# A change to a kernel

A Trainium2 kernel in raw Bass. Each change is traced through the code before it is run; then its result is given, and at the end why.

## The inputs

From the reference program:

~~~python
kernel_name = 'mk_gnn_preln_d4_gnn_r16_18b6f2'
~~~

The reference program's inputs, by name, type and shape:

~~~text
x: float32 [3125, 128]
src: int32 [100000]
dst: int32 [100000]
edge_attr_16: float32 [100000, 16]
edge_type_8: int32 [100000]
edge_weight: float32 [100000]
L0_gnn_W: float32 [128, 128]
L0_gnn_att_src: float32 [8, 16]
L0_gnn_att_dst: float32 [8, 16]
L0_gnn_bias: float32 [128]
L0_gnn_gamma: float32 [128]
L0_gnn_beta: float32 [128]
L1_gnn_comp1: float32 [8, 8]
L1_gnn_V1: float32 [8, 128, 128]
L1_gnn_bias1: float32 [128]
L1_gnn_comp2: float32 [8, 8]
L1_gnn_V2: float32 [8, 128, 128]
L1_gnn_bias2: float32 [128]
L2_gnn_Wq: float32 [128, 512]
L2_gnn_bq: float32 [512]
L2_gnn_Wk: float32 [128, 512]
L2_gnn_bk: float32 [512]
L2_gnn_Wv: float32 [128, 512]
L2_gnn_bv: float32 [512]
L2_gnn_Wskip: float32 [128, 128]
L2_gnn_bskip: float32 [128]
L2_gnn_Wbeta: float32 [384]
L2_gnn_gn_weight: float32 [128]
L2_gnn_gn_bias: float32 [128]
L2_gnn_gn_mean_scale: float32 [128]
L3_gnn_ee_w1: float32 [16, 128]
L3_gnn_ee_b1: float32 [128]
L3_gnn_ee_g1: float32 [128]
L3_gnn_ee_bb1: float32 [128]
L3_gnn_ee_w2: float32 [128, 128]
L3_gnn_ee_b2: float32 [128]
L3_gnn_mlp_w1: float32 [128, 128]
L3_gnn_mlp_b1: float32 [128]
L3_gnn_mlp_g1: float32 [128]
L3_gnn_mlp_bb1: float32 [128]
L3_gnn_mlp_w2: float32 [128, 128]
L3_gnn_mlp_b2: float32 [128]
L3_gnn_mlp_g2: float32 [128]
L3_gnn_mlp_bb2: float32 [128]
~~~

## The kernel

This version passes the check below. Parts that the changes do not touch are left out, as marked.

~~~python
import functools
from contextlib import ExitStack
import concourse.bass as bass
from concourse import mybir
F32 = mybir.dt.float32
I32 = mybir.dt.int32
ALU = mybir.AluOpType
ACT = mybir.ActivationFunctionType
AX_X = mybir.AxisListType.X
P = 128
N = 3125
E = 100000
# ... lines 13 to 19 left out
K = 2 * SS
SETS = K // 8
NQ = 4
JB = 104
assert ST + NT - 1 <= SS and SS == 4 * JB and SETS % NQ == 0
# ... lines 25 to 39 left out
def build(nc, t, out):
    ctx = ExitStack()
    with ctx:
# ... lines 43 to 45 left out
        def sem(name):
            stage_sems.append(nc.alloc_semaphore(name=name))
            return stage_sems[-1]
# ... lines 49 to 64 left out
        drel = sb("drel", [P, K])
# ... lines 66 to 75 left out
        iota_row = sb("iota_row", [P, P])
# ... lines 77 to 79 left out
        PS = ctx.enter_context(nc.psum_tensor("PS", [P, 4096], F32))
# ... lines 81 to 105 left out
        def v3(ap, n=D):
            return ap.rearrange("p (t f) -> p t f", f=n)
        def bc_in(ap, n):
            return ap.unsqueeze(len(ap.shape)).to_broadcast(list(ap.shape) + [n])
        def bc_mid(ap, n):
            return ap.unsqueeze(1).to_broadcast([ap.shape[0], n, ap.shape[1]])
        def bcast_load(eng, dst, src):
            return eng.dma_start(dst, src.partition_broadcast(P))
        def load_tiles(eng, row, at, top):
            _, values = nc.values_load_multi_w_load_instructions(row[0:1, bass.ds(at, 4)], engines=[eng], min_val=0, max_val=top,
                skip_runtime_bounds_check_because="every tile number and step is clamped to this range on chip, where it is computed")
            return values
        def needed_groups(dve, row, done):
            dve.tensor_scalar(row, estep[:, 3::4], 2, None, ALU.arith_shift_right).then_inc(done, 1)
            dve.wait_ge(done, 1)
            dve.tensor_scalar(row, row, 1, None, ALU.add).then_inc(done, 1)
        def load_need(eng, row, s):
            return nc.values_load(row[0:1, s:s + 1], engines=[eng], min_val=1, max_val=GATHERS)
        class Chain:
            def __init__(self, name, eng):
                self.sem, self.n, self.eng = sem(name), 0, eng
            def __call__(self, ins):
# ... lines 128 to 133 stand in the diff
            return dram_ap[(NT - 1) * P:N, :]
        GROUPS = [(4 * g, min(4 * g + 4, NT)) for g in range(7)]
        def stage_norm(name, table=False, then=None, beside=None):
            s_cen, s_sq, s_var, s_std, s_h, s_t = (sem(name + x) for x in ("_cen", "_sq", "_var", "_std", "_h", "_t"))
            s_e, s_o, s_te, s_ix = (sem(name + x) for x in ("_e", "_o", "_te", "_ix"))
            N0 = 23000
            mu, var, std = A[:, N0:N0 + NT], A[:, N0 + 32:N0 + 32 + NT], A[:, N0 + 64:N0 + 64 + NT]
            sq, es = A[:, N0 + 128:N0 + 128 + NW], A[:, N0 + 128 + NW:N0 + 128 + 2 * NW]
            with nc.Block() as block:
                if table:
                    @block.sync
                    def _(sp):
                        sp.dma_start(es, edge_sum).then_inc(s_e, 16)
                        sp.dma_start(idx_last, t["src_t"]).then_inc(s_ix, 16)
                        rows = tab_h.rearrange("(t p) f -> p t f", p=P)
                        for g, (a, b) in enumerate(GROUPS):
                            sp.wait_ge(s_h, g + 1)
                            sp.dma_start(rows[:, a:b, :], v3(H[:, a * D:b * D])).then_inc(s_o, 16)
# ... lines 152 to 161 left out
                def _(dve):
# ... lines 163 to 165 left out
                    ch(dve.tensor_reduce(mu, v3(X[:]), AX_X, ALU.add))
                    ch(dve.tensor_scalar(mu, mu, 1.0 / D, None, ALU.mult))
                    for a, b in GROUPS:
                        dve.tensor_tensor(v3(H[:, a * D:b * D]), v3(X[:, a * D:b * D]), bc_in(mu[:, a:b], D),
                                          ALU.subtract).then_inc(s_cen, 1)
                    for g, (a, b) in enumerate(GROUPS):
                        dve.wait_ge(s_sq, g + 1)
                        ins = dve.tensor_reduce(var[:, a:b], v3(sq[:, a * D:b * D]), AX_X, ALU.add)
# ... lines 174 to 179 left out
                    for a, b in GROUPS:
                        ins = dve.scalar_tensor_tensor(v3(H[:, a * D:b * D]), v3(H[:, a * D:b * D]), 0.0,
                                                       bc_in(std[:, a:b], D), ALU.max, ALU.mult)
# ... lines 183 to 229 left out
        def node_sum(pe, src, dst, s_in, s_out):
            for g, (first, last) in enumerate(GROUPS):
                pe.wait_ge(s_in, g + 1)
                for a in range(first, last):
                    ins = nc.tensor.matmul(dst, (lastmask if a == NT - 1 else ones)[:], src[:, a * D:(a + 1) * D],
                                           start=(a == 0), stop=(a == NT - 1))
            ins.then_inc(s_out, 1)
        def stage_begin():
            s_x, s_row, s_zero = sem("s_x"), sem("s_row"), sem("s_zero")
            s_iota, s_const, s_key, s_keyb = sem("s_iota"), sem("s_const"), sem("s_key"), sem("s_keyb")
# ... lines 240 to 268 left out
            with nc.Block() as block:
                @block.sync
                def _(sp):
                    sp.dma_start(last_i, t["dst"][:, SUPER - 1:SUPER].rearrange("s o -> o s"),
                                 allow_slow_non_contiguous=True).then_inc(s_row, 16)
                    sp.wait_ge(s_zero, 1)
                    sp.dma_start(v3(X[:, 0:(NT - 1) * D]), node_view(t["x"], True)).then_inc(s_x, 16)
# ... lines 276 to 300 left out
                def _(pool):
# ... lines 302 to 304 left out
                    nc.gpsimd.iota(j_i, [[JB, 4]], base=0, channel_multiplier=1).then_inc(s_iota, 1)
                    pool.wait_ge(s_const, 1)
                    nc.gpsimd.affine_select(out=ident[:], in_=ones[:], compare_op=ALU.is_equal, fill=0.0, base=0,
# ... lines 308 to 311 left out
                    for n, name in enumerate(("dst", "src", "weight")):
# ... lines 313 to 319 left out
                    nc.gpsimd.tensor_tensor(v3(dsts), tab[:, :, 0:D], bc_mid(adb, NT), ALU.mult).then_inc(s_ad, 1)
                @block.scalar
                def _(act):
# ... lines 323 to 330 left out
                    for g, (a, b) in enumerate(GROUPS):
                        act.wait_ge(s_mm, g + 1)
                        nc.scalar.copy(tab[:, a:b, 0:D], v3(PS[:, a * D:b * D])).then_inc(s_ev, 1)
                    act.wait_ge(s_ev, 7)
                    nc.scalar.copy(v3(X[:]), tab[:, :, 0:D])
                @block.vector
                def _(dve):
# ... lines 338 to 340 left out
                    dve.wait_ge(s_iota, 1)
                    dve.tensor_copy(iota_row[:], iota_i)
# ... lines 343 to 345 left out
                    ch(dve.tensor_scalar(node, iota_row[:, 0:NT], float(P), pidx[:, 0:1], ALU.mult, ALU.add))
                    dve.tensor_scalar(away, node, -1.0, None, ALU.mult)
                    dve.wait_ge(s_row, 16)
# ... lines 349 to 365 left out
                    ch(dve.tensor_reduce(mu, v3(X[:]), AX_X, ALU.add))
                    ch(dve.tensor_scalar(mu, mu, 1.0 / D, None, ALU.mult))
                    for a, b in GROUPS:
                        dve.tensor_tensor(v3(H[:, a * D:b * D]), v3(X[:, a * D:b * D]), bc_in(mu[:, a:b], D),
                                          ALU.subtract).then_inc(s_cen, 1)
                    for g, (a, b) in enumerate(GROUPS):
                        dve.wait_ge(s_sq, g + 1)
                        ins = dve.tensor_reduce(lvar[:, a:b], v3(sq[:, a * D:b * D]), AX_X, ALU.add)
# ... lines 374 to 377 left out
                    for a, b in GROUPS:
                        dve.scalar_tensor_tensor(v3(H[:, a * D:b * D]), v3(H[:, a * D:b * D]), 0.0,
                                                 bc_in(std[:, a:b], D), ALU.max, ALU.mult).then_inc(s_h, 1)
# ... lines 381 to 390 left out
                    ch(dve.tensor_tensor(v3(srcs), tab[:, :, 0:D], bc_mid(asb, NT), ALU.mult))
                    dve.tensor_reduce(tab[:, :, D:D + 8], srcs.rearrange("p (t h c) -> p t h c", t=NT, c=16), AX_X,
                                      ALU.add).then_inc(s_st, 1)
                    for i, dst in enumerate((drel, idx_src, wgt)):
                        for g in range(2):
                            dve.wait_ge(s_tp, 2 * i + g + 1)
                            bank = (2 * i + g) * 512
                            o = dst[:].rearrange("p (j g) -> p g j", g=2)[:, g, :]
# ... lines 399 to 410 left out
                    pe.wait_ge(s_slot, 1)
                    for i, src in enumerate((sl[0], sl[1], raw[2])):
                        for g in range(2):
                            pe.wait_ge(s_ev, min(2 * i + g + 1, 7))
                            for b in range(4):
                                o = (2 * i + g) * 512 + b * JB
                                ins = nc.tensor.transpose(PS[:, o:o + JB],
                                                          src[0:JB, b * SUPER + g * P:b * SUPER + (g + 1) * P],
                                                          ident[0:JB, 0:JB])
                            ins.then_inc(s_tp, 1)
            return ad
        QUERY_M = att[:, 5128:5640], att[:, 5640:5644], att[:, 5644:5648], att[0:4, 5648:5649]
        EDGE_W = [A[:, 30104 + D * i:30104 + D * (i + 1)] for i in range(3)]
# ... lines 424 to 429 stand in the diff
            o += RG * 1024
            Y = [A[:, o + 8 * WY * i:o + 8 * WY * (i + 1)].rearrange("p (k f) -> p k f", f=WY) for i in range(2)]
            o += 16 * WY
            GE = A[:, o:o + NQ * 1024]
            assert o + NQ * 1024 <= 29000
            M, MW = ([att[:, 2048 * j + 1024 * i:2048 * j + 1024 * (i + 1)] for i in range(2)] for j in range(2))
            pos, need = HT[0:1, 0:SS].bitcast(I32), HT[0:1, SS:SS + SETS].bitcast(I32)
            turns = PlainTurns("s2_pl", plain, 1560)
            full = plain.full
            stage_sems.extend(full)
            landed = sem("s2_landed")
            attr_full = [sem(f"s2_at{q}") for q in range(NQ)]
            m_done, w_done, sum_done, add_done, z_done, r_done, s_ones, s_pos, s_ew = (
                sem("s2_" + x) for x in ("m", "w", "s", "a", "z", "r", "one", "pos", "ew"))
            with nc.Block() as block:
                @block.sync
                def _(sp):
# ... lines 447 to 451 left out
                    for s in range(SETS):
# ... lines 453 to 463 left out
                def _(pool):
                    pool.sem_inc(landed, plain.GROUPS)
                    for g in range(plain.GROUPS, GROUPS_N):
                        if g >= RG:
                            pool.wait_ge(sum_done, 4 * (g - RG + 7))
# ... lines 469 to 481 left out
                def _(act):
                    ahead.scalar(act)
                    turns.scalar(act)
                    ahead.scalar_last(act)
                    for s in range(SETS):
                        act.wait_ge(z_done, s + 1)
                        if s >= 2:
                            act.wait_ge(sum_done, 4 * (s - 1))
# ... lines 490 to 494 left out
                        act.wait_ge(m_done, s + 1)
                        for k in range(8):
                            ins = nc.scalar.activation(MW[s % 2][:, k * P:(k + 1) * P], M[s % 2][:, k * P:(k + 1) * P],
# ... lines 498 to 500 left out
                def _(pe):
# ... lines 502 to 512 left out
                        ins.then_inc(z_done, 1)
                    ahead.tensor(pe)
                    turns.tensor(pe)
                    ahead.tensor_last(pe)
                    features(0)
                    pe.wait_ge(s_pos, 3)
                    pe.wait_ge(turns.s_row, plain.BLOCKS)
                    for s in range(SETS):
                        if s + 1 < SETS:
                            features(s + 1)
                        at = load_tiles(mybir.EngineType.PE, pos, s * 4, 4 * RG - 1)
                        groups = load_need(mybir.EngineType.PE, need, s)
                        pe.wait_ge(r_done, s + 1)
                        pe.wait_ge(w_done, s + 1)
                        pe.wait_ge(landed, groups)
                        if s == 0:
                            pe.wait_ge(ahead.s_b7e, 4)
                        for u, e in enumerate(at):
                            if s:
                                pe.wait_ge(add_done, 2 * (4 * s + u - 3))
                            b = u * 512
                            for g in range(2):
                                k = 2 * u + g
                                nc.tensor.matmul(PS[:, b:b + D], MW[s % 2][:, k * P:(k + 1) * P],
                                                 G[:, bass.ds(e * (2 * D) + g * D, D)], start=(g == 0), stop=(g == 1))
                            for g in range(2):
                                k = 2 * u + g
                                ins = nc.tensor.matmul(PS[:, b + D:b + W], M[s % 2][:, k * P:(k + 1) * P],
                                                       Y[s % 2][:, k, :], start=(g == 0), stop=(g == 1))
                            ins.then_inc(sum_done, 1)
                @block.vector
                def _(dve):
                    ch = Chain("s2_c", dve)
                    turns.masks(dve)
                    ch(dve.memset(GE[0:32, :], 1.0))
                    for y in Y:
                        ch(dve.memset(y[:, :, D:WY], 1.0))
                    dve.sem_inc(s_ones, 1)
                    needed_groups(dve, need, s_pos)
                    dve.tensor_scalar(pos, estep[:], 4 * RG - 1, None, ALU.bitwise_and).then_inc(s_pos, 1)
                    ch(dve.memset(ACC, 0.0))
# ... lines 554 to 570 stand in the diff
                        tiles = load_tiles(mybir.EngineType.DVE, ntile, s * 4, NT - 1)
# ... lines 572 to 577 stand in the diff
                                a = ACC[:, bass.ds(n * W + lo, hi - lo)]
                                dve.tensor_tensor(a, a, PS[:, u * 512 + lo:u * 512 + hi], ALU.add).then_inc(add_done, 1)
            return ACC
        def stage_gat(ad, aside):
            LAG, RG = 8, 12
            CH = SETS // 4
# ... lines 584 to 589 stand in the diff
            MT = [A[:, o + 2048 + 1024 * i:o + 3072 + 1024 * i] for i in range(2)]
            M = [A[:, o + 4096 + 1024 * i:o + 5120 + 1024 * i] for i in range(2)]
            ACC = A[:, o + 6144:o + 6144 + NT * W]
            o += 6144 + NT * W
            assert o <= 24576
            Y = [att[:, 1088 * i:1088 * (i + 1)].rearrange("p (k h c) -> p k h c", k=8, h=8) for i in range(2)]
            E = [HT[:, 2560 + 256 * i:2816 + 256 * i] for i in range(2)]
            EX = [att[:, 2560 + 256 * i:2816 + 256 * i] for i in range(2)]
            XS, SC, DX = (att[:, 3072 + 256 * i:3328 + 256 * i] for i in range(3))
            RST = att[:, 3840:4097]
            KEY = [att[:, 4104 + 128 * i:4232 + 128 * i] for i in range(2)]
            FM, LM = att[:, 4360:4488], att[:, 4488:4616]
            pq, f8 = att[:, 4616:4620], att[:, 4624:4632]
            e1 = [att[:, 4640 + 64 * i:4704 + 64 * i] for i in range(2)]
# ... lines 604 to 608 left out
            OH, BD = att[0:2, o:o + 128], att[0:2, o + 128:o + 136]
            mx, dd, fx = (att[0:2, o + 136 + 4 * i:o + 140 + 4 * i] for i in range(3))
            delta = att[0:2, o + 148:o + 150]
            r0 = att[0:2, o + 152:o + 152 + CH]
            assert o + 200 <= 6080
            NS, QUADS = 4, SETS // 8
            SEL = [H[:, 512 * i:512 * (i + 1)] for i in range(NS)]
            SRC = [H[:, 2048 + 512 * i:2560 + 512 * i] for i in range(2)]
            ROWS_T, WS = att[:, 6080:6592], idx_b[:, 0:P].bitcast(F32)
            BANK = PS[:, 2048:2560]
            quad_src = src_rows.rearrange("(m u v) e -> m u v e", u=4, v=8)
            s_src = [sem(f"f_src{q}") for q in range(2)]
            dist_done, sel_act, sel_dve, pick_done, rows_done, turned, freed, made, s_ws, s_keep = (
# ... lines 622 to 627 stand in the diff
            (mt_done, s_ab, mm_done, read_done, e_done, t1_done, x_done, mask_done, f_done, t2_done, r_done, d_ready,
             fx_done, pq_ready, t3_done, p_done, d_done, t4_done, ex_done, scale_done, m_done, y_done, sum_done,
             add_done, copy_done, s_row, w_done) = (sem("f_" + x) for x in (
                 "mt", "ab", "mm", "rd", "e", "t1", "x", "mask", "f", "t2", "r", "dr", "fx", "pr", "t3", "p", "d", "t4",
                 "ex", "sc", "m", "y", "sum", "add", "cp", "row", "w"))
            rows = drel_rows.rearrange("j e -> (j e)").unsqueeze(0)
            slots = key_rows.rearrange("j (g e) -> (j g) e", g=2)
            def picked(s):
                return s >= 8 and s % 2 == 1
            def landed_count(s):
                return sum(112 if picked(v) else 128 for v in range(s % RG, s + 1, RG))
            def chunks(s):
                q, v = s // 8 + 1, s % 8
                return [(q, c) for c in range(min(4 * v, NT), min(4 * v + 4, NT))] if q < QUADS else []
            def act_chunks(s):
                return [NA * (q - 1) + ACT_TILES.index(c) for q, c in chunks(s) if c in ACT_TILES] if s < SETS else []
            def flag(c):
                return kf[:, 32 * c:32 * c + 1]
            def step_of(s):
                return (s // 4 - 1, s % 4) if 4 <= s < SETS + 4 else (None, None)
            with nc.Block() as block:
                @block.sync
                def _(sp):
# ... lines 651 to 663 left out
                    sp.dma_start(kf, slots[:, 0:1].rearrange("c o -> o c").to_broadcast([2, K]),
                                 allow_slow_non_contiguous=True).then_inc(s_row, 16)
                    sp.dma_start(kl, slots[:, P - 1:P].rearrange("c o -> o c").to_broadcast([2, K]),
                                 allow_slow_non_contiguous=True).then_inc(s_row, 16)
                    sp.dma_start(r0, drel_rows.rearrange("(c j) e -> c (j e)", j=16)[:, 0:1].rearrange("c o -> o c")
                                 .to_broadcast([2, CH]), allow_slow_non_contiguous=True).then_inc(s_row, 16)
                    load_key(0)
                    load_key(1)
                    sp.dma_start(tab_h.rearrange("(t p) f -> p t f", p=P), v3(H[:])).then_inc(s_keep, 16)
# ... lines 673 to 676 left out
                    for s in range(2, SETS):
# ... lines 678 to 690 left out
                    sp.dma_start(v3(X[:, 0:(NT - 1) * D]), node_view(t["x"], True)).then_inc(s_keep, 16)
                    sp.dma_start(X[0:NLAST, (NT - 1) * D:NW], node_view(t["x"], False)).then_inc(s_keep, 16)
                    sp.dma_start(v3(H[:]), tab_h.rearrange("(t p) f -> p t f", p=P)).then_inc(s_keep, 16)
                    sp.wait_ge(s_keep, 64)
                @block.gpsimd
                def _(pool):
                    for s in range(SETS):
# ... lines 698 to 706 left out
                def _(act):
                    def onehots(s):
                        act.wait_ge(s_db[s % 2], 16 * (s // 2 + 1))
                        if s >= 2:
                            act.wait_ge(mm_done, s - 1)
                        nc.scalar.activation(MT[s % 2], DB[s % 2], ACT.Abs, bias=pidx[:, 0:1], scale=-1.0
                                             ).then_inc(s_ab, 1)
                        act.wait_ge(s_ab, s + 1)
                        nc.scalar.activation(MT[s % 2], MT[s % 2], ACT.Relu, bias=ones[:, 0:1], scale=-1.0
                                             ).then_inc(mt_done, 1)
                    def copy_weights(s):
                        act.wait_ge(ex_done, s // 4 + 1)
                        if s >= 2:
                            act.wait_ge(sum_done, 4 * (s - 1))
# ... lines 721 to 750 left out
                    onehots(0)
                    for s in range(SETS + LAG):
                        if s + 1 < SETS:
                            onehots(s + 1)
                        if s >= LAG:
                            copy_weights(s - LAG)
                        if s % 8 == 7 and s < SETS - 8:
                            rows_out(s // 8 + 1)
                        c, b = step_of(s)
                        if b == 0:
                            act.wait_ge(t1_done, c + 1)
                            if c:
                                act.wait_ge(d_done, c)
                            nc.scalar.copy(XS, B7[:, 128:384]).then_inc(x_done, 1)
                        elif b == 2:
                            act.wait_ge(d_ready, c + 1)
# ... lines 767 to 772 stand in the diff
                            if c >= 2:
                                act.wait_ge(copy_done, 4 * (c - 1))
                            nc.scalar.activation(EX[c % 2], B7[:, 128:384], ACT.Exp).then_inc(ex_done, 1)
                        mine = act_chunks(s)
                        for n, j in enumerate(mine):
                            if n == 0:
                                distance(j)
                            if n + 1 < len(mine):
                                distance(mine[n + 1])
                            select(j)
                        if s % 8 == 7 and s < SETS - 8:
                            rows_back(s // 8 + 1)
                        if s + 2 < SETS and picked(s + 2):
                            row_in(s + 2)
                @block.vector
# ... lines 788 to 793 stand in the diff
                        ch(dve.memset(cont[:, 0:1], -BIG))
                        ch(dve.tensor_tensor(cont[:, 1:K], kf[:, 1:K], kl[:, 0:K - 1], ALU.not_equal))
                        ch(dve.tensor_scalar(cont[:, 1:K], cont[:, 1:K], -BIG, None, ALU.mult))
                        ch(dve.tensor_tensor(kl, kf, kl, ALU.not_equal))
                        ch(dve.tensor_scalar(kl, kl, -BIG, None, ALU.mult))
                        ch(dve.tensor_tensor(back[:, 0:K - 1], cont[:, 1:K], kl[:, 0:K - 1], ALU.add))
                        ch(dve.memset(back.rearrange("p (c j) -> p c j", j=32)[:, :, 31:32], -BIG))
                        ch(dve.tensor_tensor(link, cont, kl, ALU.add))
                        ch(dve.tensor_scalar(kf, cont, -1.0, None, ALU.is_ge))
                        dve.memset(RST[:, 0:1], -BIG)
                        dve.memset(RST[:, 128:129], -BIG)
                        dve.memset(RST[:, 256:257], -BIG)
                        dve.memset(T33, -BIG)
                        dve.memset(R33, -BIG)
# ... lines 808 to 810 left out
                    def masks(c):
# ... lines 812 to 814 left out
                        ch(dve.tensor_tensor(r, bc_mid(k[:, 1:P], 2), bc_mid(k[:, 0:P - 1], 2), ALU.not_equal))
# ... lines 816 to 824 left out
                    def chain(c):
# ... lines 826 to 829 left out
                        dve.tensor_copy(l3[:, :, 1:33], bc_mid(link[:, sl], 4))
                        dve.tensor_copy(b3, bc_mid(back[:, sl], 4))
                        dve.tensor_scalar(OH, iota_row[0:2, :], r0[:, c:c + 1], None, ALU.is_equal)
# ... lines 833 to 838 left out
                        ch(dve.tensor_tensor(p3, r3[:, :, 0:32], bc_mid(cont[:, sl], 4), ALU.add))
                        dve.tensor_tensor(q3[:, :, 0:31], rb3[:, :, 1:32], bc_mid(cont[:, 32 * c + 1:32 * c + 32], 4),
# ... lines 841 to 844 left out
                        dve.scalar_tensor_tensor(BD.rearrange("p (g h) -> p g h", g=2), bc_mid(fx, 2), -1.0,
                                                 bc_in(delta, 4), ALU.add, ALU.mult).then_inc(pq_ready, 1)
# ... lines 847 to 859 left out
                    def rescale(c):
                        n = dve.value_load(ntile[0:1, 16 * c:16 * c + 1], min_val=0, max_val=NT - 1)
                        a = ACC[:, bass.ds(n * W, W)].rearrange("p (h c) -> p h c", c=17)
                        dve.wait_ge(add_done, 16 * c + 1)
                        ch(dve.scalar_tensor_tensor(a, bc_in(f8, 17), 1.0, a, ALU.add, ALU.mult))
                    def add_up(s):
                        if s % 4 == 0:
                            rescale(s // 4)
                        tiles = load_tiles(mybir.EngineType.DVE, ntile, s * 4, NT - 1)
                        for u, n in enumerate(tiles):
                            ss = 4 * s + u
                            dve.wait_ge(sum_done, ss + 1)
                            dve.wait_ge(add_done, ss + 1)
                            a, b = ACC[:, bass.ds(n * W, W)], (ss % RS) * 512
                            dve.tensor_tensor(a, a, PS[:, b:b + W], ALU.add).then_inc(add_done, 1)
# ... lines 875 to 886 stand in the diff
                        dve.tensor_tensor(Y[s % 2][:, :, :, 0:16],
                                          g[:, :, 0:D].rearrange("p k (h c) -> p k h c", h=8), bc_in(w, 16), ALU.mult
                                          ).then_inc(y_done, 1)
                    def select(q, c):
                        i = NT * (q - 1) + c
                        if c == DVE_TILES[0]:
                            dve.wait_ge(s_src[q % 2], 16 * ((q + 1) // 2))
                        if i >= NS:
                            dve.wait_ge(pick_done, i - NS + 1)
                        dve.tensor_scalar(SEL[i % NS], SRC[q % 2], node[:, c:c + 1], None, ALU.is_equal
                                          ).then_inc(sel_dve, 1)
                    def scores(s):
                        c, q = s // 4, s % 4
# ... lines 900 to 921 left out
                    for s in range(SETS + LAG + 1):
# ... lines 923 to 927 left out
                        if LAG <= s < SETS + LAG:
# ... lines 929 to 931 left out
                        if s < SETS:
# ... lines 933 to 939 left out
                def _(pe):
# ... lines 941 to 952 left out
                    def softmax_step(s):
                        c, b = step_of(s)
                        if s < SETS:
# ... lines 956 to 980 left out
                    def sums(s, half):
                        for u in range(2 * half, 2 * half + 2):
# ... lines 983 to 986 left out
                            for g in range(2):
                                k = 2 * u + g
                                ins = nc.tensor.matmul(PS[:, b:b + W], M[s % 2][:, k * P:(k + 1) * P],
                                                       Y[s % 2][:, k, :, :].rearrange("p h c -> p (h c)"),
                                                       start=(g == 0), stop=(g == 1))
                            ins.then_inc(sum_done, 1)
# ... lines 993 to 1007 left out
                    for s in range(SETS + LAG):
                        if s < SETS:
                            score_products(s)
                        if s >= SETS and step_of(s)[1] is not None:
# ... lines 1012 to 1016 left out
                        if s < SETS and step_of(s)[1] is not None:
                            softmax_step(s)
                        if s >= LAG:
                            sums(s - LAG, 1)
                        if s < SETS:
                            for q, c in chunks(s):
                                pick(q, c)
                            if s % 8 == 7 and s // 8 + 1 < QUADS:
                                turn(s // 8 + 1)
            return ACC
        def stage_sum(name, table, bias, aside, plan, plain):
            RG, RM, GROUPS_N = plain.RG, 4, -(-ST // 4)
            G = A[:, 0:RG * 1024]
            M = [att[:, 1024 * i:1024 * (i + 1)] for i in range(RM)]
            pos = HT[0:1, 2368:2368 + SS].bitcast(I32)
            first = A[:, 30208:30720]
# ... lines 1033 to 1039 stand in the diff
                    sp.dma_start(v3(first), bias.unsqueeze(0).unsqueeze(0).to_broadcast([P, 4, D])).then_inc(s_first, 16)
                    aside.loads(sp)
                    aside.stores(sp)
                @block.scalar
                def _(act):
                    turns.scalar(act)
                    aside.scalar(act)
                    plan.scalar(act)
                @block.gpsimd
                def _(pool):
                    for g in range(plain.GROUPS, GROUPS_N):
                        if g >= RG:
                            pool.wait_ge(sum_done, g - RG + 7)
                        for c in range(8 * g, min(8 * g + 8, 2 * ST)):
                            o = (c % (8 * RG)) * D
                            pool.indirect_dma_start(
                                out=G[:, o:o + D], out_offset=None, in_=table,
                                in_offset=bass.IndirectOffsetOnAxis(ap=idx_row[:, c:c + 1], axis=0)
                            ).then_inc(full[g % RG], 16)
                @block.vector
                def _(dve):
                    parts = aside.vector(dve)
                    parts.update(plan.vector(dve))
                    dve.tensor_scalar(pos, estep[:], 4 * RG - 1, None, ALU.bitwise_and).then_inc(s_pos, 1)
                    turns.masks(dve)
                    for s in range(SETS):
                        if s in parts:
                            parts[s]()
                        if s == RM:
                            turns.vector(dve)
# ... lines 1070 to 1078 stand in the diff
                def _(pe):
                    parts = aside.tensor(pe)
                    turns.tensor(pe)
                    pe.wait_ge(s_first, 16)
                    for b in range(7):
                        nc.tensor.matmul(PS[:, b * 512:(b + 1) * 512], ident[:], first, start=True, stop=True)
                    pe.wait_ge(s_pos, 1)
                    for s in range(SETS):
                        if s in parts:
                            parts[s]()
                        tiles = load_tiles(mybir.EngineType.PE, ntile, s * 4, NT - 1)
                        at = load_tiles(mybir.EngineType.PE, pos, s * 4, 4 * RG - 1)
                        pe.wait_ge(m_done, s + 1)
                        if s < plain.GROUPS:
                            pe.wait_ge(turns.s_row, 8 * (s + 1))
                        elif s < GROUPS_N:
                            pe.wait_ge(full[s % RG], 128 * (s // RG) + 16 * min(8, 2 * ST - 8 * s))
                        for u, (n, e) in enumerate(zip(tiles, at)):
                            acc = PS[:, bass.ds(n * D, D)]
                            for g in range(2):
                                k = 2 * u + g
                                ins = nc.tensor.matmul(acc, M[s % RM][:, k * P:(k + 1) * P],
                                                       G[:, bass.ds(e * (2 * D) + g * D, D)],
                                                       start=False, stop=True, skip_group_check=True)
                        ins.then_inc(sum_done, 1)
        def stage_last_sum(name, table):
            RG, RM, NS, GROUPS_N, QUADS = 16, 4, 8, -(-ST // 4), ST // 16
# ... lines 1106 to 1115 left out
            M = [att[:, 1024 * i:1024 * (i + 1)] for i in range(RM)]
# ... lines 1117 to 1120 left out
            s_pos = sem(name + "_pos")
            m_done, sum_done, s_zero = sem(name + "_m"), sem(name + "_s"), sem(name + "_z")
# ... lines 1123 to 1129 left out
            with nc.Block() as block:
# ... lines 1131 to 1140 left out
                def _(pool):
                    for g in range(GROUPS_N):
                        if g >= RG:
                            pool.wait_ge(sum_done, g - RG + 7)
# ... lines 1145 to 1151 left out
                def _(act):
# ... lines 1153 to 1170 left out
                    def rows_in(q):
                        act.wait_ge(turn_done, q + 1)
                        if 4 * q >= RG:
                            act.wait_ge(sum_done, 4 * q + 3 - RG + 7)
                        o = (4 * q % RG) * 1024
                        nc.scalar.copy(G[:, o:o + 4096].rearrange("p (g k) -> p g k", g=4)[:, :, 7 * D:8 * D], v3(BANK)
# ... lines 1177 to 1188 left out
                def _(dve):
                    dve.memset(zeros, 0.0).then_inc(s_zero, 1)
                    dve.tensor_scalar(pos, estep[:], 4 * RG - 1, None, ALU.bitwise_and).then_inc(s_pos, 1)
                    def select(q, c):
# ... lines 1193 to 1197 left out
                        dve.tensor_scalar(SEL[i % NS], SRC[q % 2], node[:, c:c + 1], None, ALU.is_equal
# ... lines 1199 to 1201 left out
                    for s in range(SETS):
# ... lines 1203 to 1205 left out
                        m = M[s % RM]
                        if s >= RM:
                            dve.wait_ge(sum_done, s - RM + 1)
                        for k in range(8):
                            ins = dve.tensor_scalar(m[:, k * P:(k + 1) * P], iota_row[:],
                                                    drel[:, s * 8 + k:s * 8 + k + 1], None, ALU.is_equal)
                        ins.then_inc(m_done, 1)
                @block.tensor
                def _(pe):
# ... lines 1215 to 1235 left out
                    pe.wait_ge(s_pos, 1)
                    for s in range(SETS):
# ... lines 1238 to 1243 left out
                        pe.wait_ge(m_done, s + 1)
# ... lines 1245 to 1248 left out
                        for u, (n, e) in enumerate(zip(tiles, at)):
                            acc = PS[:, bass.ds(n * D, D)]
                            for g in range(2):
                                k = 2 * u + g
                                ins = nc.tensor.matmul(acc, M[s % RM][:, k * P:(k + 1) * P],
                                                       G[:, bass.ds(e * (2 * D) + g * D, D)],
                                                       start=False, stop=True, skip_group_check=True)
                        ins.then_inc(sum_done, 1)
        def bn_vector(dve, ch, Z, gamma, beta, v, mean_scale=None, by_group=None):
# ... lines 1258 to 1263 left out
            for a, b in GROUPS:
                dve.tensor_tensor(v3(Z[:, a * D:b * D]), v3(Z[:, a * D:b * D]), bc_mid(mean, b - a), ALU.subtract
# ... lines 1266 to 1272 left out
            ch(dve.tensor_tensor(v3(Z), v3(Z), bc_mid(std, NT), ALU.mult))
            if by_group is None:
                ch(dve.tensor_tensor(v3(Z), v3(Z), bc_mid(beta, NT), ALU.add))
                return
            for a, b in GROUPS:
                z = v3(Z[:, a * D:b * D])
                dve.tensor_tensor(z, z, bc_mid(beta, b - a), ALU.add).then_inc(by_group, 1)
# ... lines 1280 to 1292 left out
        def stage_gat_end(ACC):
# ... lines 1294 to 1300 left out
            with nc.Block() as block:
# ... lines 1302 to 1307 left out
                def _(dve):
# ... lines 1309 to 1312 left out
                    ch(dve.tensor_tensor(Z.rearrange("p (t h c) -> p t h c", t=NT, c=16),
                                         a4[:, :, :, 0:16], bc_in(r3, 16),
                                         ALU.mult))
                    dve.wait_ge(s_w, 48)
                    for a, b in GROUPS:
                        z = v3(Z[:, a * D:b * D])
                        dve.tensor_tensor(z, z, bc_mid(bias, b - a), ALU.add).then_inc(bn[0], 1)
# ... lines 1320 to 1329 left out
        class PlainRows:
            RG = 16
            def __init__(self, name, wr, groups, base, load):
                self.GROUPS, self.BLOCKS, self.base, self.load = groups, 8 * groups, base, load
                self.full = [lasting_sem(f"{name}_g{q}") for q in range(self.RG)]
                self.wr = wr
                self.idx = small[:, 128:128 + self.BLOCKS].bitcast(I32)
                self.typ = small[:, 160:160 + self.BLOCKS]
                self.s_ix, self.s_tab = sem(name + "_ix"), sem(name + "_tab")
            def loads(self, sp):
                if self.load:
                    sp.dma_start(self.idx, t["src_t"][:, 0:self.BLOCKS]).then_inc(self.s_ix, 16)
            def store(self, sp, s_h):
                sp.wait_ge(s_h, 7)
                sp.dma_start(tab_x.rearrange("(t p) f -> p t f", p=P), v3(H[:])).then_inc(self.s_tab, 16)
            def gpsimd(self, pool):
# ... lines 1346 to 1348 left out
                for c in range(self.BLOCKS):
# ... lines 1350 to 1353 left out
        class PlainTurns:
            def __init__(self, name, plain, at):
                self.plain = plain
                self.s_mask, self.s_turn, self.s_xt, self.s_z, self.s_t, self.s_ta, self.s_half, self.s_row = (
                    sem(name + x) for x in ("_mask", "_turn", "_xt", "_z", "_t", "_ta", "_half", "_row"))
                o = at
                self.mask = HT[:, o:o + 8 * plain.BLOCKS]
# ... lines 1361 to 1365 left out
            def tensor(self, pe):
                n = self.plain.BLOCKS
# ... lines 1368 to 1387 left out
            def scalar(self, act):
                n = self.plain.BLOCKS
# ... lines 1390 to 1397 left out
                for b in range(n):
                    if b + 1 < n:
                        turned(b + 1)
                    if b % 2:
                        act.wait_ge(self.s_z, b + 1)
                        if b >= 3:
                            act.wait_ge(self.s_row, b - 1)
# ... lines 1405 to 1408 left out
            def masks(self, dve):
                m3 = self.mask.rearrange("p (b r) -> p b r", r=R_REL)
                dve.tensor_tensor(m3, bc_in(self.plain.typ, R_REL), bc_mid(iota_row[:, 0:R_REL], self.plain.BLOCKS),
                                  ALU.is_equal).then_inc(self.s_mask, 1)
            def vector(self, dve):
                dve.wait_ge(self.s_mask, 1)
                for b in range(self.plain.BLOCKS):
# ... lines 1416 to 1418 left out
                    else:
                        dve.wait_ge(self.s_z, b + 1)
                        m = bc_in(self.mask[:, R_REL * b:R_REL * (b + 1)], D)
                        dve.tensor_tensor(v3(w), v3(PS[:, 0:1024]), m, ALU.mult).then_inc(self.s_t, 1)
# ... lines 1423 to 1427 left out
                    dve.tensor_tensor(self.row(b), w[:, 0:D], w[:, D:2 * D], ALU.add).then_inc(self.s_row, 1)
        class RelRows:
# ... lines 1430 to 1436 left out
            def vector(self, dve):
                dve.wait_ge(self.s_ix, 32)
                if self.plain:
                    dve.tensor_copy(self.plain.typ, self.typ[:, 0:self.plain.BLOCKS])
# ... lines 1441 to 1528 left out
        class EdgeSum:
            def __init__(self, name, ACC):
                self.s_t, self.s_te, self.s_mm, self.s_out, self.s_x, self.s_b, self.s_s = (
                    sem(name + x) for x in ("_t", "_te", "_mm", "_out", "_x", "_b", "_s"))
# ... lines 1533 to 1537 left out
            def vector(self, dve):
                dve.tensor_copy(self.degree, self.a3[:, :, 2 * D]).then_inc(self.s_b, 1)
                dve.tensor_tensor(v3(X[:]), self.a3[:, :, 0:D], v3(X[:]), ALU.add).then_inc(self.s_x, 1)
# ... lines 1541 to 1643 left out
        class Queries:
# ... lines 1645 to 1658 left out
            def sync(self, sp, s_h):
                sp.dma_start(npair, pair_n.rearrange("c p -> (c p)").unsqueeze(0)).then_inc(self.s_np, 16)
                sp.wait_ge(s_h, 7)
                sp.dma_start(tab_x.rearrange("(t p) f -> p t f", p=P), v3(H[:])).then_inc(self.s_tab, 16)
# ... lines 1663 to 1733 left out
        def stage_attention(pairs):
# ... lines 1735 to 1764 left out
            (s_nf, s_ct, s_hot, s_cp, s_cpe, s_one, s_nb, turn_done, xt_done, score_done, mask_done, t_done, d_done,
             p_done, f_done, back_done, pb_done, sum_done, acc_done) = (sem("a_" + x) for x in (
# ... lines 1767 to 1769 left out
            with nc.Block() as block:
# ... lines 1771 to 1789 left out
                def _(pool):
                    for g in range(pairs.AHEAD, NG):
                        if g >= RG:
                            pool.wait_ge(sum_done, 2 * (g - RG + 1))
                        pairs.gather(pool, g)
                @block.tensor
                def _(pe):
# ... lines 1797 to 1828 left out
                    def sums(g):
# ... lines 1830 to 1833 left out
                        for v in range(2):
# ... lines 1835 to 1840 left out
                            ins.then_inc(sum_done, 1)
# ... lines 1842 to 1851 left out
                def _(act):
# ... lines 1853 to 1862 left out
                    def move_back(g):
                        act.wait_ge(back_done, g + 1)
                        if g >= 2:
                            act.wait_ge(sum_done, 2 * (g - 1))
# ... lines 1867 to 1891 left out
                def _(dve):
# ... lines 1893 to 1904 left out
                    dve.tensor_scalar(hot, nf[0:TN, :], pidx[0:TN, 0:1], None, ALU.is_equal).then_inc(s_hot, 1)
# ... lines 1906 to 1937 left out
                    def add_up(g, u, n):
                        if u == 0:
                            dve.wait_ge(f_done, g + 1)
                        if u % 2 == 0:
                            dve.wait_ge(sum_done, 2 * g + u // 2 + 1)
# ... lines 1943 to 1958 left out
        def stage_transformer_end(ACC):
# ... lines 1960 to 1979 left out
            with nc.Block() as block:
# ... lines 1981 to 2050 left out
                def _(dve):
# ... lines 2052 to 2057 left out
                    def normalise(g):
                        lo, hi = GROUPS[g]
                        z = a4[:, 4 * lo:4 * hi, 0:D]
                        dve.tensor_tensor(z, z, bc_in(rd[:, 4 * lo:4 * hi], D), ALU.mult).then_inc(s_zn, 1)
# ... lines 2062 to 2091 left out
                    ch(dve.tensor_tensor(v3(SK), v3(SK), bc_in(sg, D), ALU.mult))
# ... lines 2093 to 2103 left out
        class PairPlan:
# ... lines 2105 to 2114 left out
            def scalar(self, act):
                act.dma_start(self.last, t["dst"].rearrange("s (g e) -> (s g) e", g=2)[:, P - 1:P]
# ... lines 2117 to 2127 left out
            def vector(self, dve):
# ... lines 2129 to 2137 left out
                def counts():
                    dve.wait_ge(self.s_kb, 32)
                    ch(dve.tensor_scalar(self.jf, iota_row[0:PB, 0:PC], float(PB), pidx[0:PB, 0:1], ALU.mult, ALU.add))
# ... lines 2141 to 2151 left out
        class PairRows:
# ... lines 2153 to 2157 left out
            def gpsimd(self, pool):
                for name, raw in (("dst", self.di), ("src", self.si)):
# ... lines 2160 to 2164 left out
            def vector(self, dve):
# ... lines 2166 to 2168 left out
                dve.tensor_tensor(d3, i3, bc_in(pair_base[0:PB, :], P), ALU.subtract).then_inc(self.s_d, 1)
# ... lines 2170 to 2214 left out
        class EdgeStatistics:
            def __init__(self):
                (self.s_ld, self.s_cs, self.s_m, self.s_cen, self.s_gm, self.s_g, self.s_r, self.s_rc, self.s_t, self.s_tw, self.s_v,
                 self.s_var, self.s_std, self.s_row, self.s_row2) = (
# ... lines 2219 to 2239 left out
            def stores(self, sp):
                sp.wait_ge(self.s_row, 1)
# ... lines 2242 to 2274 left out
            def vector(self, dve):
                ch = Chain("e_c", dve)
                mean, std, row, cov = self.mean, self.std, self.row, self.cov
                def masks():
                    ch(dve.tensor_copy(self.ri, iota_row[:]))
# ... lines 2280 to 2283 left out
                    ch(dve.tensor_tensor(self.selm, self.qf[:, 0:16], self.rf[:, 0:16], ALU.is_equal))
# ... lines 2285 to 2288 left out
                    ch(dve.tensor_tensor(self.bm, self.pf, self.rf, ALU.is_equal))
# ... lines 2290 to 2293 left out
                def centre():
# ... lines 2295 to 2299 left out
                    dve.tensor_tensor(a3, a3, bc_mid(mean[0:EP, :], EQ), ALU.subtract).then_inc(self.s_cen, 1)
                def fold():
# ... lines 2302 to 2318 left out
                    dve.tensor_tensor(row, row, self.bb1[0:1, :], ALU.add).then_inc(self.s_row, 1)
                return {18: masks, 20: column_parts, 23: centre, 37: fold}
        def stage_mlp(Z):
# ... lines 2322 to 2334 left out
            with nc.Block() as block:
                @block.sync
                def _(sp):
# ... lines 2338 to 2343 left out
                    for i in range(3):
                        sp.wait_ge(s_out, 2 * i + 2)
                        sp.dma_start(rows[:, 8 * i:8 * i + 8, :], v3(Z[:, 8 * i * D:8 * (i + 1) * D])).then_inc(s_st, 16)
# ... lines 2347 to 2414 left out
        plain = PlainRows("p1", A[:, 29184:30208], 4, 0, True)
# ... lines 2416 to 2419 left out
        plain = PlainRows("p2", PLAIN_W, 3, PLAIN_AT, False)
# ... lines 2421 to 2438 left out
def kernel(x, src, dst, edge_attr_16, edge_type_8, edge_weight, **weights):
# ... lines 2440 to 2449 left out
    arrays["dst"] = rows(dst, NP)
# ... lines 2451 to 2471 left out
~~~

## The check

Each version is built for the chip and then run in the instruction-level simulator with its race detector on. The run must end, and the outputs must be finite and agree with the reference within bounds. A version can fail by a data race, a semaphore race, a deadlock, NaN or inf, wrong values, a read of memory that it has not written, or a refusal by the build. The simulator fills memory that was never written with NaN and refuses most reads of bytes that still belong to an earlier tile. The race detector takes semaphore waits and drains, with what follows from them, as order. Queue order serves between TensorE's matmuls and transposes, except in the row-tile case below; on another engine it does not order a compute instruction's write after an earlier compute instruction's read, whatever the distance. It also counts as data races, when nothing orders them, two engines on one PSUM bank and 32-partition quadrant, reads included; two matmuls from different row tiles of one tiling mode into one bank and quadrant; and two Pool instructions in which different Q7 cores both read or both write the same 16 partitions, the cores being counted from each operand's start partition. A wait on an engine's compute instruction covers its earlier compute instructions. Most reads of SBUF or PSUM bytes last written under another tensor's name are refused, padding included.

## Change 1, to the kernel above

~~~diff
--- before.py
+++ after.py
@@ -128,6 +128,8 @@
                 self.n += 1
                 ins.then_inc(self.sem, 1)
                 self.eng.wait_ge(self.sem, self.n)
+        def onehot_set(dve, dst, iota_ps, s):
+            return dve.tensor_tensor(v3(dst), bc_mid(iota_ps, 8), bc_in(drel[:, 8 * s:8 * s + 8], P), ALU.is_equal)
         def node_view(dram_ap, full):
             if full:
                 return dram_ap[0:(NT - 1) * P, :].rearrange("(t p) f -> p t f", p=P)
@@ -424,6 +426,7 @@
         PLAIN_AT, PLAIN_W = 6432, A[:, 29000:30024]
         def stage_edges(table, edge_w, ahead, plain):
             RG, GROUPS_N, W, WY = plain.RG, -(-ST // 4), 2 * D + 1, D + 1
+            IOTA = PS[:, 3 * 512 + 384:4 * 512]
             ACC = A[:, 0:NT * W]
             o = PLAIN_AT
             G = A[:, o:o + RG * 1024]
@@ -554,17 +557,12 @@
                     ahead.vector(dve)
                     turns.vector(dve)
                     def onehots(s):
-                        if s >= 2:
-                            dve.wait_ge(sum_done, 4 * (s - 1))
-                        for k in range(8):
-                            c = 8 * s + k
-                            ins = dve.tensor_scalar(M[s % 2][:, k * P:(k + 1) * P], iota_row[:], drel[:, c:c + 1], None,
-                                                    ALU.is_equal)
-                        ins.then_inc(m_done, 1)
+                        onehot_set(dve, M[s % 2], IOTA, s).then_inc(m_done, 1)
+                    dve.wait_ge(turns.s_row, plain.BLOCKS)
+                    ch(dve.tensor_copy(IOTA, iota_row[:]))
                     onehots(0)
+                    onehots(1)
                     for s in range(SETS):
-                        if s + 1 < SETS:
-                            onehots(s + 1)
                         if s == 24:
                             dve.wait_ge(s_ew, 48)
                             dve.tensor_tensor(v3(X[:]), v3(X[:]), bc_mid(EDGE_W[2], NT), ALU.add)
@@ -572,6 +570,8 @@
                         for u, n in enumerate(tiles):
                             ss = 4 * s + u
                             dve.wait_ge(sum_done, ss + 1)
+                            if u == 3 and s + 2 < SETS:
+                                onehots(s + 2)
                             for v, (lo, hi) in enumerate(((0, W // 2), (W // 2, W))):
                                 if ss or v:
                                     dve.wait_ge(add_done, 2 * ss + v)
@@ -584,6 +584,7 @@
             RS, W = 4, 136
             B7 = PS[:, 3584:4096]
             EXP = [PS[:, 2560 + 512 * i:2816 + 512 * i] for i in range(2)]
+            IOTA = [PS[:, 2816 + 512 * i:2944 + 512 * i] for i in range(2)]
             G = A[:, 256:256 + RG * 1088]
             o = 256 + RG * 1088
             DB = [A[:, o + 1024 * i:o + 1024 * (i + 1)] for i in range(2)]
@@ -622,6 +623,7 @@
                 sem("f_" + x) for x in ("dist", "sela", "seld", "pick", "rows", "turned", "freed", "made", "ws", "keep"))
             kf, kl, cont = (HT[0:2, K * i:K * (i + 1)] for i in range(3))
             link, back = A[0:2, 28800:28800 + K], A[0:2, 29632:29632 + K]
+            s_iota = sem("f_iota")
             full = [sem(f"f_g{q}") for q in range(RG)]
             s_db = [sem(f"f_db{q}") for q in range(2)]
             s_kd = [sem(f"f_kd{q}") for q in range(2)]
@@ -767,6 +769,8 @@
                             nc.scalar.activation(fx, dd, ACT.Exp, scale=flag(c)).then_inc(fx_done, 1)
                         elif b == 3:
                             act.wait_ge(t4_done, c + 1)
+                            if c == 0:
+                                act.wait_ge(s_iota, 1)
                             if c >= 2:
                                 act.wait_ge(y_done, 4 * (c - 1))
                             nc.scalar.activation(EXP[c % 2], B7[:, 128:384], ACT.Exp).then_inc(w_done, 1)
@@ -788,6 +792,10 @@
                 def _(dve):
                     ch = Chain("f_c", dve)
                     relation = aside.vector(dve)
+                    for a in IOTA:
+                        ins = dve.tensor_copy(a, iota_row[:])
+                    ins.then_inc(s_iota, 1)
+                    dve.wait_ge(s_iota, 1)
                     dve.memset(ACC, 0.0).then_inc(add_done, 1)
                     def flags():
                         dve.wait_ge(s_row, 48)
@@ -875,12 +883,9 @@
                     def weigh(s):
                         if s >= 2:
                             dve.wait_ge(sum_done, 4 * (s - 1))
-                        for k in range(8):
-                            ins = dve.tensor_scalar(M[s % 2][:, k * P:(k + 1) * P], iota_row[:],
-                                                    drel[:, 8 * s + k:8 * s + k + 1], None, ALU.is_equal)
-                        ins.then_inc(m_done, 1)
                         c, q = s // 4, s % 4
                         dve.wait_ge(w_done, c + 1)
+                        onehot_set(dve, M[s % 2], IOTA[c % 2], s).then_inc(m_done, 1)
                         dve.wait_ge(full[s % RG], landed_count(s))
                         w = EXP[c % 2].rearrange("p (h j) -> p j h", j=32)[:, 8 * q:8 * q + 8, :]
                         g = G[:, (s % RG) * 1088:(s % RG + 1) * 1088].rearrange("p (k f) -> p k f", f=136)
@@ -1033,7 +1038,8 @@
             turns = PlainTurns(name + "_pl", plain, 0)
             full = plain.full
             stage_sems.extend(full)
-            s_first, s_pos, m_done, sum_done = (sem(name + x) for x in ("_first", "_pos", "_m", "_s"))
+            s_first, s_pos, m_done, sum_done, s_iota = (sem(name + x) for x in ("_first", "_pos", "_m", "_s", "_iota"))
+            IOTA = PS[:, 3584:3712]
             with nc.Block() as block:
                 @block.sync
                 def _(sp):
@@ -1070,9 +1076,12 @@
                         m = M[s % RM]
                         if s >= RM:
                             dve.wait_ge(sum_done, s - RM + 1)
+                        if s == 40:
+                            dve.tensor_copy(IOTA, iota_row[:]).then_inc(s_iota, 1)
+                            dve.wait_ge(s_iota, 1)
                         for k in range(8):
                             c = s * 8 + k
-                            ins = dve.tensor_scalar(m[:, k * P:(k + 1) * P], iota_row[:], drel[:, c:c + 1],
+                            ins = dve.tensor_scalar(m[:, k * P:(k + 1) * P], IOTA if s >= 40 else iota_row[:], drel[:, c:c + 1],
                                                     wgt[:, c:c + 1], ALU.is_equal, ALU.mult)
                         ins.then_inc(m_done, 1)
                 @block.tensor
~~~

### Trace

1. The hunks, in order.
- 128: adds `onehot_set`, one `tensor_tensor` over a [P, 8, P] view with the row operand `iota_ps`.
- 424: `stage_edges` gains `IOTA = PS[:, 1920:2048]`, the tail of bank 3.
- 554: `onehots` becomes one instruction, and its wait on `sum_done` goes. A wait on `turns.s_row` and a copy into IOTA are added, then `onehots(0)` and `onehots(1)` up front. The in-loop call at the top goes.
- 572: `onehots(s + 2)` at u == 3, after `sum_done >= 4s+4`.
- 584, 622: `stage_gat` gains two IOTA rows beside EXP (banks 5 and 6) and the semaphore `f_iota`.
- 767: ACT waits on `s_iota` at c == 0.
- 788: DVE copies both rows, increments once and waits.
- 875: the `w_done` wait now comes before the one-hot build.
- 1033, 1070: `stage_sum` gains IOTA at the start of bank 7, copied at s == 40 and read from then on.

2. Shapes. `first` is 512 columns viewed as 4 by D, so D = 128 = P. `v3(dst)` over 1024 columns is [128, 8, 128]; `bc_mid(iota_ps, 8)` and `bc_in(drel[...], P)` have the same shape. Is the operand pair legal for VectorE? One input is in PSUM, `drel` is in SBUF and the output is in SBUF. The Trainium skill's PSUM page allows at most one PSUM tensor input, and the copy into PSUM is fp32 from `iota_row`, a 4-byte write. Legal.

3. Bytes in `stage_edges`. W = 257. The sum for u = 3 occupies columns 1536 to 1792, and IOTA 1920 to 2047. They do not overlap, so no value is overwritten. They are one bank, bank 3, on all four quadrants, so VectorE reads of IOTA and TensorE writes of the u = 3 sum need an order. A matmul with `start=True` clears only written-bits, so the row's data survives it.

4. Steady state of that bank. On DVE in trip s at u = 3: wait `sum_done >= 4s+4`, then `onehots(s + 2)` reads bank 3, then two adds take `add_done` to 2(4s+4). On PE in trip s+1 the u = 3 group waits `add_done >= 2 * (4 * (s + 1) + 3 - 3)` = 8s+8. With s = 0 that is 8, and the adds of ss = 3 bring 7 and 8, both after `onehots(2)` on DVE. A wait on those adds covers the earlier one-hot. With s = 50, PE needs 408 and the adds of ss = 203 give it. The PE groups that run meanwhile, u = 0, 1, 2 of trip s+1, write banks 0 to 2. In the other direction, `sum_done >= 4s+4` puts trip s's bank 3 write before the read. At SETS - 2 no further one-hot is issued. The steady loop is ordered.

5. Reuse of M without the removed wait. `onehots(s + 2)` writes M[s % 2] after `sum_done >= 4s+4`, by which time all matmuls of set s have read M and MW. ACT's read of M for set s precedes `w_done` s+1, which PE waited for. `onehots(0)` and `onehots(1)` fill different buffers. PE's trip s+1 needs a one-hot for s+1, issued in trip s-1 or up front, so no cycle forms here.

6. First trip. Does anything hold PE's s = 0 write to bank 3 behind `onehots(1)`? DVE issues copy, `onehots(0)` (`m_done` 1), `onehots(1)` (`m_done` 2). ACT for s = 0 does `act.wait_ge(m_done, s + 1)`, which is 1, then the eight MW activations feeding `w_done`. PE for s = 0 waits `r_done >= 1`, `w_done >= 1`, `landed >= groups` and `ahead.s_b7e >= 4`. Then `if s:` skips the `add_done` wait for all four u. The groups u = 0 to 3 go out, the last writing PS[:, 1536:1793] in bank 3.

7. Could another wait supply the order? `m_done` 1 is the increment of `onehots(0)`, not of `onehots(1)`. `s_pos >= 3` comes from `needed_groups` and the `pos` write, before both one-hots. `turns.s_row >= plain.BLOCKS` also predates them, since DVE itself waits for it before the copy. `landed` counts gathered groups: its printed start is a Pool `sem_inc`, and the gathers depend on `sum_done`, not on one-hots. `s_b7e` belongs to `ahead`, whose vector part is called before. `z_done` comes from PE, and ACT's set-0 chain has `sum_done` waits only for s >= 2. DVE's next actions after `onehots(1)` are waits on `sum_done`, which hold DVE, not PE.

8. So the VectorE read of bank 3 in `onehots(1)` and the TensorE write of bank 3 in trip 0, u = 3 have no path either way. DVE does not wait for `sum_done` before `onehots(1)`, and PE needs only `onehots(0)`. ACT's eight activations may make the PE late in practice, but that is time and not a semaphore. The Trainium skill's PSUM page says two engines on one bank and quadrant collide even at disjoint columns, and the check counts that as a data race. The old code was free of it, because its `onehots(1)` read `iota_row` in SBUF.

9. `stage_gat`. EXP[0] is 2560:2816 and IOTA[0] 2816:2944, bank 5; the second pair lies in bank 6. ACT's first write waits `s_iota >= 1`, whose increment rides the second copy and covers the first. For c = 2, ACT waits `y_done >= 4`; the DVE one-hots of sets 0 to 3 precede those Y products. `weigh` of chunk c reads its row after `w_done >= c+1`, and parity keeps chunk c+1's EXP write in the other bank. `sum_done` still guards M. Whether `aside` touches banks 5 or 6 is left out.

10. `stage_sum`. Sums reach column 3199, bank 6; IOTA is in bank 7. The initial matmuls write banks 0 to 6. The copy is awaited before the reads. The printed vector parts of the edge statistics end at key 37, before 40; the tensor parts' banks are left out.

11. Ranking. The only fault found is the bank 3 pair in the prologue of `stage_edges`: `onehots(1)` against the first u = 3 sum. The missing order does not depend on data. Values would probably stay right, so the forecast is that the race detector reports a PSUM bank conflict, with a small allowance for an unprinted line that orders the pair.

Verdict before the run: it fails with a data race (chance of passing: 10 in 100).

### Result

The version failed with a data race.

~~~text
PsumBankConflict: PSUM bank conflict (core 0): PE WRITE(PS) and the earlier DVE READ(PS) both use PSUM bank 3, partitions 0-31, and nothing orders them: the earlier instruction is DVE instruction #3142 and engine PE is only synchronized with DVE instructions through #3141.
Prior Instruction I-58096 : DVE TensorTensor out=[dt.float32@att_set+1024:[[6656, 128], [1, 1024]]] in=[dt.float32@PS_set+1920:[[4096, 128], [0, 8], [1, 128]], dt.float32@drel_set+8:[[832, 128], [1, 8], [0, 128]]] op=AluOpType.is_equal  update:S[s2_m]++1
Current Instruction I-46781 :  PE Matmult out=[dt.float32@PS_set+1536:[[4096, 128], [1, 128]]] in=[dt.float32@arena_set:R[PE_tmp_46779][[30720, 128], [1, 128]], dt.float32@att_set+2816:[[6656, 128], [1, 128]]] start_tensor_calc=True stop_tensor_calc=False tile_size=(128, 128) tile_position=(0, 0) 
~~~

## Trying a fix

Steps 6 to 8 found this. DVE #3142, writing att+1024 (`M[1]`) from `drel`+8, is `onehots(1)`; `PS`+1536 with att+2816 (`MW[0]`, k = 6) is trip 0, u = 3. PE needs `m_done` 2. No other printed place has the slip.

~~~diff
--- before.py
+++ after.py
@@ -531,4 +531,5 @@
                         if s == 0:
                             pe.wait_ge(ahead.s_b7e, 4)
+                            pe.wait_ge(m_done, 2)
                         for u, e in enumerate(at):
                             if s:
~~~

The second `m_done` increment rides `onehots(1)`, so the new wait puts that read before every sum of trip 0. DVE reaches it without needing a sum, so no cycle forms. The third increment follows `sum_done` 4 and hence the wait. From trip 1 on, `add_done` orders bank 3. The remaining risk is a hidden conflict between the new rows in banks 5, 6 or 7 and left-out lines of `aside` or `plan`. Chance of passing: 77 in 100.

The patched version passed the check.

The pass confirms that `m_done` 2 is the order that was missing; the patched version was not run on a chip. The patch cures the fault and keeps every IOTA row. It gives up an overlap: groups u = 0 to 2 of trip 0, which write banks 0 to 2, now wait for `onehots(1)` too, though u = 3 alone needs it. The same wait placed just before the u = 3 group of trip 0 would order the same pair and leave those three groups free; that was not run.

## Why change 1 failed

The deciding rule is the check's, repeated by the message: two engines on one PSUM bank and quadrant need an order, reads included. The Trainium skill's PSUM page says an overlap raises `PSUM_COLLISION` and mostly gives the reader wrong data, disjoint columns included. On a chip the one-hots of set 1 could therefore come out wrong if the two overlap in time, which was not run. Before the change the one-hots read `iota_row` in SBUF, so the matmul had no such partner.

The trace in hindsight. Steps 6 to 8 decided it and hold. Step 11's forecast that "Values would probably stay right" was not tested in the failing version, because the race detector stopped the run. The pass of the patched version, which keeps the `stage_gat` and `stage_sum` rows, settles for the simulator the doubts that steps 9 and 10 left on unprinted lines. Step 7 rested partly on the left-out parts of `ahead` and `landed`; "only synchronized with DVE instructions through #3141" settles those too.

To carry over. When a constant row moves from SBUF into the spare columns of a PSUM bank that another engine uses, order every access to the row, the copy that fills it included, against every access by another engine to the same bank and quadrant, and check the prologue separately where the loop's wait is skipped on the first trip and reads are issued ahead.
